# Output stage reworked: transposed output projection with the bias added on ScalarE, an eight-block load ring, and the residual add moved to GpSimd

A Trainium2 kernel in raw Bass, reviewed for correctness before it was run.

## The reference

~~~python
import numpy as np
import jax
import jax.numpy as jnp
def _softmax(x, axis=-1):
    return jax.nn.softmax(x, axis=axis)
def _gelu(x):
    return jax.nn.gelu(x, approximate=True)
def _silu(x):
    return jax.nn.silu(x)
def _sigmoid(x):
    return jax.nn.sigmoid(x)
def _layernorm(x, axis=-1, eps=1e-05):
    m = jnp.mean(x, axis=axis, keepdims=True)
    v = jnp.var(x, axis=axis, keepdims=True)
    return (x - m) / jnp.sqrt(v + eps)
def _scatter_add(tgt, idx, src, axis=0):
    return tgt.at[idx].add(src)
def _segment_sum(src, seg, n):
    return jax.ops.segment_sum(src, seg, n)
kernel_name = 'mk_recurrent_d1_jaxref_r4_9406a7'
def setup_inputs(seed: int=0):
    np.random.seed(seed)
    _w = jnp.asarray
    def _L0_attn_setup():
        import jax, jax.numpy as jnp
        import numpy as np
        import math
        EMBED_DIM = 256
        NUM_HEADS = 16
        HEAD_DIM = EMBED_DIM // NUM_HEADS
        key = jax.random.key(seed)
        ks = jax.random.split(key, 5)
        B, S, D = (2, 512, EMBED_DIM)
        s = 1.0 / math.sqrt(D)
        x = jax.random.normal(ks[0], (B, S, D), dtype=jnp.float32)
        W_qkv = jax.random.normal(ks[1], (3 * D, D), dtype=jnp.float32) * s
        b_qkv = jax.random.normal(ks[2], (3 * D,), dtype=jnp.float32) * 0.01
        W_out = jax.random.normal(ks[3], (D, D), dtype=jnp.float32) * s
        b_out = jax.random.normal(ks[4], (D,), dtype=jnp.float32) * 0.01
        return {'x': x, 'W_qkv': W_qkv, 'b_qkv': b_qkv, 'W_out': W_out, 'b_out': b_out}
    _L0_attn_in = _L0_attn_setup()
    def _L0_ffn_setup():
        import jax, jax.numpy as jnp
        import numpy as np
        B, S, H = (2, 1024, 256)
        I = 128
        E = 8
        TOPK = 2
        NGROUP = 2
        TOPK_GROUP = 1
        ROUTED_SCALE = 1.0
        def _silu(x):
            return x * jax.nn.sigmoid(x)
        key = jax.random.key(seed)
        ks = jax.random.split(key, 9)
        def w(k, shape, s=0.05):
            return jax.random.normal(k, shape, dtype=jnp.float32) * s
        return {'hidden_states': jax.random.normal(ks[0], (B, S, H), dtype=jnp.float32), 'router_weight': w(ks[1], (E, H)), 'correction_bias': w(ks[2], (E,)), 'w_gate': w(ks[3], (E, H, I)), 'w_up': w(ks[4], (E, H, I)), 'w_down': w(ks[5], (E, I, H)), 'sw_gate': w(ks[6], (H, I)), 'sw_up': w(ks[7], (H, I)), 'sw_down': w(ks[8], (I, H))}
    _L0_ffn_in = _L0_ffn_setup()
    _d = {'L0_attn_x': _L0_attn_in['x'], 'L0_attn_W_qkv': _L0_attn_in['W_qkv'], 'L0_attn_b_qkv': _L0_attn_in['b_qkv'], 'L0_attn_W_out': _L0_attn_in['W_out'], 'L0_attn_b_out': _L0_attn_in['b_out'], 'L0_ffn_router_weight': _L0_ffn_in['router_weight'], 'L0_ffn_correction_bias': _L0_ffn_in['correction_bias'], 'L0_ffn_w_gate': _L0_ffn_in['w_gate'], 'L0_ffn_w_up': _L0_ffn_in['w_up'], 'L0_ffn_w_down': _L0_ffn_in['w_down'], 'L0_ffn_sw_gate': _L0_ffn_in['sw_gate'], 'L0_ffn_sw_up': _L0_ffn_in['sw_up'], 'L0_ffn_sw_down': _L0_ffn_in['sw_down']}
    _x0 = _d['L0_attn_x']
    _d['L0_attn_x'] = jax.random.normal(jax.random.fold_in(jax.random.key(seed), 1), (4, 2048, 256), dtype=_x0.dtype)
    del _x0
    return _d
def reference(L0_attn_x, L0_attn_W_qkv, L0_attn_b_qkv, L0_attn_W_out, L0_attn_b_out, L0_ffn_router_weight, L0_ffn_correction_bias, L0_ffn_w_gate, L0_ffn_w_up, L0_ffn_w_down, L0_ffn_sw_gate, L0_ffn_sw_up, L0_ffn_sw_down):
    def _L0_attn_ref(x, W_qkv, b_qkv, W_out, b_out):
        import jax, jax.numpy as jnp
        import numpy as np
        import math
        EMBED_DIM = 256
        NUM_HEADS = 16
        HEAD_DIM = EMBED_DIM // NUM_HEADS
        B, S, D = x.shape
        H, Hd = (NUM_HEADS, HEAD_DIM)
        slopes = jnp.power(2.0, 8.0 * jnp.arange(0, -H, -1, dtype=jnp.float32) / H)
        qkv = x @ W_qkv.T + b_qkv
        qkv = qkv.reshape(B, S, 3, H, Hd).transpose(2, 0, 3, 1, 4)
        q, k, v = (qkv[0], qkv[1], qkv[2])
        scores = jnp.einsum('bhqd,bhkd->bhqk', q, k) / math.sqrt(Hd)
        pos = jnp.arange(S)
        rel = jnp.abs(pos[None, :] - pos[:, None]).astype(jnp.float32)
        bias = -slopes[:, None, None] * rel
        probs = jax.nn.softmax(scores + bias[None], axis=-1)
        out = jnp.einsum('bhqk,bhkd->bhqd', probs, v)
        out = out.transpose(0, 2, 1, 3).reshape(B, S, D)
        return out @ W_out.T + b_out
    def _L0_ffn_ref(hidden_states, router_weight, correction_bias, w_gate, w_up, w_down, sw_gate, sw_up, sw_down):
        import jax, jax.numpy as jnp
        import numpy as np
        B, S, H = (2, 1024, 256)
        I = 128
        E = 8
        TOPK = 2
        NGROUP = 2
        TOPK_GROUP = 1
        ROUTED_SCALE = 1.0
        def _silu(x):
            return x * jax.nn.sigmoid(x)
        b, s, h = hidden_states.shape
        x = hidden_states.reshape(-1, h)
        logits = x @ router_weight.T
        scores = jax.nn.sigmoid(logits)
        scores_for_choice = scores + correction_bias[None, :]
        e_per_g = E // NGROUP
        group_scores = jax.lax.top_k(scores_for_choice.reshape(-1, NGROUP, e_per_g), 2)[0].sum(-1)
        group_idx = jax.lax.top_k(group_scores, TOPK_GROUP)[1]
        group_mask = jax.nn.one_hot(group_idx, NGROUP, dtype=scores.dtype).sum(1)
        score_mask = jnp.repeat(group_mask, e_per_g, axis=1)
        masked = jnp.where(score_mask > 0, scores_for_choice, 0.0)
        topk_idx = jax.lax.top_k(masked, TOPK)[1]
        topk_w = jnp.take_along_axis(scores, topk_idx, axis=1)
        topk_w = topk_w / (topk_w.sum(-1, keepdims=True) + 1e-20)
        topk_w = topk_w * ROUTED_SCALE
        comb = (jax.nn.one_hot(topk_idx, E, dtype=x.dtype) * topk_w[..., None]).sum(1)
        g = jnp.einsum('th,ehi->tei', x, w_gate)
        u = jnp.einsum('th,ehi->tei', x, w_up)
        y = jnp.einsum('tei,eih->teh', _silu(g) * u, w_down)
        routed = jnp.einsum('teh,te->th', y, comb).reshape(b, s, h)
        shared = _silu(hidden_states @ sw_gate) * (hidden_states @ sw_up) @ sw_down
        return routed + shared
    x = L0_attn_x
    xn = _layernorm(x, axis=-1)
    s = _L0_attn_ref(xn, L0_attn_W_qkv, L0_attn_b_qkv, L0_attn_W_out, L0_attn_b_out)
    g = _silu(_L0_ffn_ref(xn, L0_ffn_router_weight, L0_ffn_correction_bias, L0_ffn_w_gate, L0_ffn_w_up, L0_ffn_w_down, L0_ffn_sw_gate, L0_ffn_sw_up, L0_ffn_sw_down))
    x = x + s * g
    return x
_drawn_inputs = setup_inputs
def setup_inputs(seed=0):
    import zlib
    import numpy as np
    out = dict(_drawn_inputs(seed))
    spreads = {}
    factors = {'L0_attn_b_qkv': 35.608,
     'L0_attn_b_out': 44.359,
     'L0_ffn_correction_bias': 14.972,
     'L0_ffn_router_weight': 3.602}
    for name, (base, spread) in spreads.items():
        noise = np.random.default_rng([zlib.crc32(name.encode()), seed]).standard_normal(out[name].shape)
        drawn = base * np.exp(spread * noise) if base else spread * noise
        out[name] = jnp.asarray(drawn.astype(out[name].dtype))
    for name, factor in factors.items():
        out[name] = (out[name] * factor).astype(out[name].dtype)
    return out
~~~

## The kernel before

This version passed the check below.

Parts that the change does not touch are left out, as marked.

~~~python
import collections
import itertools
from contextlib import ExitStack
import numpy as np
import concourse.bass as bass
from concourse import mybir
ALU = mybir.AluOpType
ACT = mybir.ActivationFunctionType
AX = mybir.AxisListType
RMAX = bass.bass_isa.ReduceOp.max
F32 = mybir.dt.float32
BF16 = mybir.dt.bfloat16
F16 = mybir.dt.float16
U16 = mybir.dt.uint16
I32 = mybir.dt.int32
P = 128
B, S, D = 4, 2048, 256
H, HD = 16, 16
E, I = 8, 128
NE = E + 1
BH = B * H
DC = D // P
TB = 512
NBLK = B * S // TB
BPB = S // TB
TT = TB // P
KT = S // P
PAIRS = 6
RB = 12
RC = 3
RS = 13
R0 = RS + RC
ROWS = R0 + PAIRS * HD
DEPTH = 4
TILES = 2 * KT
RING = 3
SLOTS = 2
TILE_IN = 256
TILES_IN = 2 * B * S // TILE_IN + E
SLOTS_IN = TILES_IN * TILE_IN
WGU = 2 * DC * I
WROW = WGU + D
FF_FROM, FF_TO = 82, 328
NUMBER = 16
SORT_FROM, SORT_TO = 22, 74
ROUTE_FROM = 64
PREFIX_AT = 86
ORDER_AT = (350, 356)
FF_PARTS = {"turn": (0, 0), "take": (0, 1), "gate": (1, 0), "up": (2, 0), "tanh": (2, 1), "hid": (2, 2), "down": (3, 0), "y": (3, 1)}
MIX_FROM, MIX_TO = 333, 393
BIAS = 1 + 3 * HD
STEEP = 3
XS = 2.0 ** 11
VW = 32
EXPERTS = (E, *range(E))
LIFT = 32.0
LEAST_RECIP, MOST_RECIP = 2.0 ** -100, 2.0 ** 48
QUARTER_AT, EXTREMES_AT, DIVIDE_AT = (3, 4, 5, 6), 7, 14
TURN_K_AT = 13
QS = 2.0 ** 9
SCORE = QS * QS * HD ** 0.5
SLOPE_AT, POS_AT = 2.0 ** 15, 2.0 ** 5
SHIFT_AT_Q, SHIFT_AT_K = 2.0 ** 8, 2.0 ** 12
HALF = 64
REACH = (192, 256, 256, 384, 512, 704, 960, 1344)
UNDER = 72.0
SUMS = HD + 1
# ... lines 68 to 146 left out
def constants():
# ... lines 148 to 185 left out
    return {
# ... lines 187 to 189 left out
        "slopes": np.tile(slope[None], (P, 1)),
# ... lines 191 to 193 left out
        "lower": np.tile(low.reshape(1, E, E), (P, 1, 1)),
# ... lines 195 to 199 left out
        "spread": as_bf16(np.tile(np.ascontiguousarray(np.transpose(head_of, (2, 1, 0))).reshape(1, H, DC * P), (3, 1, 1))).reshape(3 * H, DC * P),
        "head_sum": as_bf16(head_sum),
        "decay": decay,
        "starts": np.tile(np.arange(TILES_IN, dtype=np.float32)[None] * TILE_IN, (P, 1)),
        "ids": np.tile(np.arange(B * S, dtype=np.float32).reshape(NBLK * TT, P).T[:, :, None], (1, 1, NUMBER)),
# ... lines 205 to 209 left out
class Room:
    def __init__(self, nc, ctx, tag, keep):
        self.nc, self.ctx, self.tag, self.held = nc, ctx, tag, keep["held"]
    def sb(self, name, shape, dt=F32):
        return self.ctx.enter_context(self.nc.sbuf_tensor(f"{name}_{self.tag}", shape, dt))
    def ps(self, name, shape, dt=F32):
        return self.ctx.enter_context(self.nc.psum_tensor(f"{name}_{self.tag}", shape, dt))
    def sem(self, name):
        handle = self.nc.alloc_semaphore(name=f"{name}_{self.tag}")
# ... lines 219 to 231 left out
def tokens_stage(nc, a, keep):
    gate_all = keep["gate_all"]
    with ExitStack() as ctx:
# ... lines 235 to 280 left out
        T = r.ps("T", [P, DC, TB])
        GU = r.ps("GU", [P, 4, TB])
        VY = r.ps("VY", [P, 2, TB])
        SIZE_AT, SCALE_AT, SPLIT_AT = 1, 5, 6
        AHEAD = 5
        shared_at = lambda j: GU if j + 1 < NBLK else T
        PRODUCTS = [(c, w, x) for c in range(DC) for w, x in ((0, 0), (0, 1), (1, 0))]
        ORDER = (2, 3, 0, 1)
# ... lines 289 to 339 left out
        PIECES = [(c, n) for c in range(DC) for n in range(2)]
# ... lines 341 to 348 left out
        ALL_LOADED = 16 * len(loads)
# ... lines 350 to 354 left out
        with nc.Block() as block:
# ... lines 356 to 529 left out
            def _(pool):
                nc.gpsimd.memset(zero, 0.0).then_inc(zeroed, 1)
                pool.wait_ge(zeroed, 1)
                def top_of(n, lo, hi):
                    nc.gpsimd.partition_all_reduce(power[:, lo:hi], peak[:, lo:hi], P, RMAX).then_inc(topped, 1)
                pool.wait_ge(peaked, 1)
                top_of(0, 0, 3)
                for j in range(NBLK):
# ... lines 538 to 540 left out
                    for k, m in enumerate(ORDER):
                        pool.wait_ge(part1, 4 * j + k + 1)
                        nc.gpsimd.tensor_tensor(parts[:, k, 1, :], qk[:, m, :], parts[:, k, 0, :],
                                                ALU.subtract).then_inc(part2, 1)
                    if j == 0:
                        pool.dma_start(keep["order"].rearrange("(p k) o -> p (k o)", p=P), zero).then_inc(zeros_out, 16)
            @block.scalar
            def _(act):
                def high(n, dst, src):
                    nc.scalar.activation(dst, src, ACT.Copy, scale=scale[:, n:n + 1]).then_inc(w_high, 1)
                def size(dst, src):
                    nc.scalar.activation(dst, src, ACT.Abs).then_inc(sized, 1)
# ... lines 553 to 558 left out
                def high_experts(k):
                    c, n = PIECES[k]
                    act.wait_ge(scaled, 2)
                    high(3, w_gu[:, 0, c, n, 0:E, :], raw_gu[:, c, n, 0:E, :])
                def root(j):
# ... lines 564 to 576 left out
                def take_logits(j):
                    act.wait_ge(logit_mm, j + 1)
                    nc.scalar.activation(logits[:, j * TT:(j + 1) * TT, :].rearrange("p t e -> p (t e)"), GU[:, 3, 0:TT * E],
                                         ACT.Copy, scale=undo[:, 1:2]).then_inc(logit_out, 1)
                def take_xT(j):
                    act.wait_ge(turned, j + 1)
                    if j > 1:
                        act.wait_ge(gu_mm, j - 1)
                    for c in range(DC):
                        nc.scalar.activation(xT[:, j % 2, 0, c, :], T[:, c, :], ACT.Copy, scale=XS).then_inc(xT_high, 1)
                def gated(j):
                    act.wait_ge(gu_mm, j + 1)
                    if j > 0:
                        act.wait_ge(down_mm, j)
                    nc.scalar.activation(hid[:], shared_at(j)[:, 0, :], ACT.Silu, scale=undo[:, 2:3]).then_inc(silu, 1)
                def take_v(j):
                    act.wait_ge(v_mm, j + 1)
# ... lines 594 to 599 left out
                def shift_of(j):
# ... lines 601 to 603 left out
                    nc.scalar.activation(shift[HALF:HALF + H, :], GU[HALF:HALF + H, 2, :], ACT.Identity, bias=lift[HALF:HALF + H, :],
                                         scale=SHIFT_AT_Q / SCORE).then_inc(shift_ready, 1)
                def warm_up():
                    nc.scalar.activation(spare[:], one[:], ACT.Silu)
# ... lines 608 to 616 left out
                size(size_s.rearrange("p (c n i) -> p c n i", c=DC, n=2), raw_gu[:, :, :, E, :])
                act.wait_ge(scaled, 1)
                high(0, w_qkv[:, 0], raw_qkv)
                high(1, w_r[:, 0], raw_r)
# ... lines 621 to 653 left out
            def _(dve):
# ... lines 655 to 661 left out
                def scales(lo, hi, n):
# ... lines 663 to 669 left out
                    if n == 0:
                        once(last)
                        last = v.tensor_scalar(undo_q[:], undo[:, 0:1], QS, None, ALU.mult)
                    last.then_inc(scaled, 1)
                def low_part(n, w, raw):
                    dve.wait_ge(w_high, n + 1)
                    v.scalar_tensor_tensor(out=w[:, 1], in0=raw, scalar=scale[:, n:n + 1], in1=w[:, 0],
                                           op0=ALU.mult, op1=ALU.subtract).then_inc(w_low, 1)
                def peak_experts(k):
                    dve.wait_ge(sized_e, k + 1)
# ... lines 680 to 683 left out
                def low_experts(k):
                    c, n = PIECES[k]
                    dve.wait_ge(w_high, 4 + k)
                    v.scalar_tensor_tensor(out=w_gu[:, 1, c, n, 0:E, :], in0=raw_gu[:, c, n, 0:E, :], scalar=scale[:, 3:4],
                                           in1=w_gu[:, 0, c, n, 0:E, :], op0=ALU.mult, op1=ALU.subtract).then_inc(w_low, 1)
                def ln_stats(j):
                    ln.begin(j)
# ... lines 691 to 699 left out
                def ln_apply(j):
                    dve.wait_ge(std_ready, j + 1)
                    if j > 1:
                        dve.wait_ge(turned, j - 1)
                        dve.wait_ge(xn_stored[j % 2], 16 * (j // 2))
                    ln(v.reciprocal(rstd[:], std[:]))
# ... lines 706 to 723 left out
                def take_xT(j):
# ... lines 725 to 730 left out
                    ins.then_inc(xT_low, 1)
                def gated(j):
                    dve.wait_ge(silu, j + 1)
                    v.scalar_tensor_tensor(out=hid[:], in0=shared_at(j)[:, 1, :], scalar=undo[:, 2:3], in1=hid[:],
# ... lines 735 to 750 left out
                v.scalar_tensor_tensor(out=w_gu[:, 1, :, :, E, :], in0=raw_gu[:, :, :, E, :], scalar=scale[:, 2:3],
                                       in1=w_gu[:, 0, :, :, E, :], op0=ALU.mult, op1=ALU.subtract).then_inc(w_low, 1)
                ln_stats(1)
                ln_apply(1)
                dve.wait_ge(loaded, ALL_LOADED)
                v.tensor_scalar(b_qk[:], b_qk[:], QS, None, ALU.mult).then_inc(biased, 1)
                dve.wait_ge(biased, 1)
# ... lines 758 to 784 left out
                v.tensor_copy(gate_all[:, (NBLK - 1) * TT:NBLK * TT, :].rearrange("p t d -> p (t d)"), VY[:].rearrange("p a n -> p (a n)"))
def store_head(engine, keep, n, sems):
    par, width = n % 2, block_of(n % H)
    weighted = keep["weighted"].rearrange("(n r) s -> n r s", r=HD)
    dst = weighted[n].rearrange("r (j g c) -> r g j c", g=BPB, c=width)
    line = keep["sums"][n + H:n + H + 1, :].rearrange("o (j g c) -> o g j c", g=BPB, c=width)
    for g in range(BPB):
        rows = keep["out"][par][VW * g:VW * g + SUMS, :]
        engine.dma_start(dst[:, g], rows[0:HD].rearrange("r (j c) -> r j c", c=width)).then_inc(sems[par], 16)
        engine.dma_start(line[:, g], rows[HD:SUMS].rearrange("r (j c) -> r j c", c=width)).then_inc(sems[par], 16)
def store_inverse(engine, keep, b, sem):
    for n in range(3):
        dst = keep["turned"][(3 * b + n) * H:(3 * b + n + 1) * H, :].rearrange("h (e c) -> (h e) c", c=D)
        engine.dma_start(dst, keep["recip_parts"][:, n, :]).then_inc(sem, 16)
def load_block(engine, a, keep, j):
    b, u = divmod(j, BPB)
    cols = slice(u * TB, (u + 1) * TB)
    heads = keep["weighted"].rearrange("(n r) q -> n r q", r=HD)
    for c in range(DC):
        n = b * H + 8 * c
        engine.dma_start(keep["o"][:, u, c, :], heads[n:n + 8, :, cols]).then_inc(keep["block_in"][u], 16)
    rows = a["x"].rearrange("b s d -> (b s) d")[j * TB:(j + 1) * TB, :]
    engine.dma_start(keep["x"][:, u], rows.rearrange("(t p) d -> p t d", p=P)).then_inc(keep["block_in"][u], 16)
def invert(dve, v, keep, b):
    recip, sums, parts, least, most = keep["recip"], keep["sums_in"], keep["recip_parts"], keep["least"], keep["most"]
    at = Steps(dve, keep["inverted"], 6)
    at.begin(b)
    at(v.reciprocal(recip[:], sums[:]))
    v.tensor_tensor(least[:], least[:], recip[:], ALU.min)
# ... lines 814 to 818 left out
    at.end()
def load_head(engine, keep, n):
    par = n % 2
    for dst, stack in ((keep["K"][par], keep["k_stack"]), (keep["Q"][par], keep["q_stack"])):
        rows = stack[n * HALF:(n + 1) * HALF, :]
        for half in range(2):
            engine.dma_start(dst[HALF * half:HALF * (half + 1), :], rows).then_inc(keep["stacks_in"][par], 16)
def load_v(engine, keep, n):
    par = n % 2
    b, h = divmod(n, H)
    v_rows = keep["values"].rearrange("(j p q) k -> j p (q k)", p=P, q=TT)
    src = v_rows[b * BPB:(b + 1) * BPB, :, h * TT * HD:(h + 1) * TT * HD].rearrange("g p k -> p g k")
    engine.dma_start(keep["V_raw"][par][:].rearrange("p (g t) d -> p g (t d)", g=BPB), src).then_inc(keep["v_loaded"][par], 16)
def attend_stage(nc, a, keep):
    CHUNKS, STEPS, AT = plan()
    NC, NS = len(CHUNKS), len(STEPS)
    FOLDS = [0, *itertools.accumulate(len(c.folds) for c in CHUNKS)]
    NF = FOLDS[NC]
    FIRST_CHUNK = [min(i for i, c in enumerate(CHUNKS) if c.head == h) for h in range(H)] + [NC]
    LAST_STEP = [max(i for i, s in enumerate(STEPS) if s.head == h) for h in range(H)]
    READ_AT = [None, *(min(FIRST_CHUNK[h] + 2, FIRST_CHUNK[h + 1] - 1) for h in range(1, H))]
    assert NC % SLOTS == 0 and NS % DEPTH == 0
    ENDS = [*itertools.accumulate(c.width for c in CHUNKS * B)]
    BATCH = ENDS[NC - 1]
    due = lambda first, gap, count, c: min(count, max(0, (ENDS[c] - first) // gap + 1))
    fresh = lambda first, gap, count, c: range(due(first, gap, count, c - 1) if c else 0, due(first, gap, count, c))
    FF_GAPS = [NC * b + st.chunks[0] for b in range(B) for st in STEPS if len(st.chunks) > 1
               and FF_FROM * BATCH <= 100 * ENDS[NC * b + st.chunks[0]] < FF_TO * BATCH]
    ff_gap = lambda n: FF_GAPS[n * len(FF_GAPS) // (4 * TILES_IN)]
    FF_TILES = {part: {ff_gap(4 * i + n) + later: i for i in range(TILES_IN)} for part, (n, later) in FF_PARTS.items()}
    MIX_FIRST, MIX_GAP = MIX_FROM * BATCH // 100, (MIX_TO - MIX_FROM) * BATCH // 100 // (NBLK * TT)
# ... lines 850 to 855 left out
    NT = NBLK * TT
    with ExitStack() as ctx:
        r = Room(nc, ctx, "att", keep)
        Q, V_raw, decay, turn, ident = (keep[n] for n in ("Q", "V_raw", "decay", "turn", "ident"))
        K = [[keep["K"][n], r.sb(f"K{n}_turned", [P, S], F16)] for n in range(2)]
        V = [r.sb(f"V{n}", [P, KT, VW]) for n in range(2)]
# ... lines 862 to 869 left out
        SC = r.ps("SC", [P, SLOTS, 2 * TB])
        O = r.ps("O", [P, 2, TB])
# ... lines 872 to 883 left out
        TY = r.ps("TY", [P, TB])
        GU = r.ps("GU", [P, 2, TILE_IN])
# ... lines 886 to 946 left out
        PRODUCTS = [(c, wp, xp) for c in range(DC) for wp, xp in ((0, 0), (0, 1), (1, 0))]
        w_of = lambda i, part, c, n: w[:, i % 3, 0:WGU].bitcast(F16)[:, ((part * DC + c) * 2 + n) * I:((part * DC + c) * 2 + n + 1) * I]
        with nc.Block() as block:
            @block.sync
            def _(sp):
                def load_sums(b):
                    for par in range(2):
                        sp.wait_ge(o_out[par], 128 * (H // 2) * (b + 1))
                    if b > 0:
                        sp.wait_ge(inverted, 6 * b)
                    sp.dma_start(sums[:], keep["sums"][(b + 1) * H:(b + 2) * H, :].rearrange("h (e c) -> (h e) c", c=D)).then_inc(sums_in, 16)
                def store_recips(b):
                    sp.wait_ge(inverted, 6 * (b + 1))
                    store_inverse(sp, keep, b, recip_out)
                for dst, src in route_loads:
# ... lines 962 to 981 left out
                for n in range(2):
                    sp.dma_start(keep["inverse"][0:3 * H, n, :], keep["turned"][3 * H * n:3 * H * (n + 1), :]).then_inc(keep["inverse_in"][n], 16)
                sp.dma_start(keep["spread"][:].bitcast(U16).rearrange("k c p -> k (c p)"), a["spread"]).then_inc(keep["w_o_in"], 16)
                sp.dma_start(keep["w_o"][:], a["wT_out"].rearrange("(c p) n -> p c n", p=P)).then_inc(keep["w_o_in"], 16)
                sp.wait_ge(mixed, NT)
                for u in range(BPB):
                    load_block(sp, a, keep, u)
                sp.wait_ge(o_out[0], 128 * (BH // 2))
                sp.wait_ge(o_out[1], 128 * (BH // 2 - 1))
            @block.gpsimd
            def _(pool):
                index = lambda ap: bass.IndirectOffsetOnAxis(ap=ap, axis=0)
                def sort_tile(t):
                    pool.wait_ge(expd, sort_at(t))
                    for n in range(2):
                        nc.gpsimd.indirect_dma_start(keep["order"], index(keep["place"][:, n, t:t + 1]), ids[:, t, :], None).then_inc(sorted_out, 16)
                def load_tile(i):
                    if i > 2:
                        pool.wait_ge(ff_down, i - 2)
                    nc.gpsimd.indirect_dma_start(w[:, i % 3, :], None, keep["w_rows"], index(keep["owner"][:, i:i + 1])).then_inc(w_in[i % 3], 16)
                    if i > 1:
                        pool.wait_ge(ff_turned, i - 1)
                    for t in range(2):
                        nc.gpsimd.indirect_dma_start(xs[:, i % 2, t, :], None, keep["xn"], index(row_of[:, t, i:i + 1])).then_inc(xs_in[i % 2], 16)
                def store_tile(i):
                    pool.wait_ge(ff_y, i + 1)
# ... lines 1008 to 1037 left out
            def _(pe):
# ... lines 1039 to 1078 left out
                def prefixes():
# ... lines 1080 to 1082 left out
                    pe.matmul(TY[:], earlier[:], flags, start=True, stop=True)
                    pe.matmul(GU[:].rearrange("p n k -> p (n k)"), every[:], flags, start=True, stop=True).then_inc(prefixed, 1)
                def turn_order(t):
                    pe.wait_ge(order_in, 16 * (t + 1))
                    pe.transpose(TY[:, t * TILES_IN:(t + 1) * TILES_IN], order[:, :, 0], ident[0:TILES_IN, 0:TILES_IN]).then_inc(order_turned, 1)
                def turn_tile(i):
                    pe.wait_ge(xs_in[i % 2], 32 * (i // 2 + 1))
# ... lines 1090 to 1136 left out
            def _(act):
                def gate_tanh(i):
                    act.wait_ge(ff_gu, 2 * i + 2)
                    if i > 0:
                        act.wait_ge(ff_half, i)
                    nc.scalar.activation(th[:], GU[:, 0, :], ACT.Tanh, scale=halve[:, 0:1]).then_inc(ff_tanh, 1)
                for b in range(B):
                    for c, chunk in enumerate(CHUNKS):
                        act.wait_ge(scored, NC * b + c + 1)
                        done = NS * b + chunk.step + 1 - DEPTH
                        if c == STEPS[chunk.step].chunks[0] and done > 0:
                            act.wait_ge(pv, done)
                        start = chunk.runs[0][1]
                        nc.scalar.activation(probs[chunk.step % DEPTH][:, chunk.base:chunk.base + chunk.width],
                                             SC[:, c % SLOTS, start:start + chunk.width], ACT.Exp, scale=1 / SCORE).then_inc(expd, 1)
                        for i in ff_due("tanh", NC * b + c):
                            gate_tanh(i)
            @block.vector
            def _(dve):
# ... lines 1156 to 1158 left out
                def turn_k(n):
                    dve.wait_ge(stacks_in[n % 2], 64 * (n // 2 + 1))
                    v.tensor_scalar(K[n % 2][1][:], K[n % 2][0][:], turn[:], None, ALU.mult).then_inc(k_turned, 1)
                def stage_v(n):
                    dve.wait_ge(v_loaded[n % 2], 16 * (n // 2 + 1))
# ... lines 1164 to 1186 left out
                def take_tile(i):
# ... lines 1188 to 1193 left out
                    v.scalar_tensor_tensor(out=xT[:, 1].rearrange("p c n -> p (c n)"), in0=TY[:], scalar=XS, in1=flat,
                                           op0=ALU.mult, op1=ALU.subtract).then_inc(xT_ready, 1)
                def take_order():
                    dve.wait_ge(order_turned, 2)
                    v.tensor_copy(row_of[:].rearrange("p t i -> p (t i)"), TY[:, 0:2 * TILES_IN]).then_inc(order_ready, 1)
                def gated(i):
                    dve.wait_ge(ff_tanh, i + 1)
                    dve.wait_ge(ff_gu, 2 * i + 2)
# ... lines 1202 to 1376 left out
                            take_y(tile)
                        for tile in mix_due(NC * b + c):
                            mix(tile)
                    if h == H - 1:
                        read_out(n)
def deliver_stage(nc, a, keep, out_dram):
    gate_all, o, x, w_o, inverse, spread = (keep[n] for n in ("gate_all", "o", "x", "w_o", "inverse", "spread"))
    block_in, inverse_in, w_o_in, inverted = keep["block_in"], keep["inverse_in"], keep["w_o_in"], keep["inverted"]
    out, sums, least, most, within = (keep[n] for n in ("out", "sums_in", "least", "most", "within"))
    with ExitStack() as ctx:
        r = Room(nc, ctx, "del", keep)
        b_o = r.sb("b_o", [3, D])
        b_part = r.sb("b_part", [3, D], BF16)
        b_rest = r.sb("b_rest", [3, D])
        b_parts = r.sb("b_parts", [3, D], BF16)
        b_v = r.sb("b_v", [P, DC])
        b_v_wide = r.sb("b_v_wide", [P, DC, 3])
        mark = r.sb("mark", [3, 3])
        ones = r.sb("ones", [P, 1])
        ones_row = r.sb("ones_row", [3, P], BF16)
        fine = r.sb("fine", [P, 1])
        y = r.sb("y", [P, 2, TT, D])
        Z = r.ps("Z", [P, 2, 2, TB])
        PER = r.ps("PER", [P, DC, TB])
        G = r.ps("G", [P, TB])
        loaded = r.sem("loaded")
        widened, carried, summed = r.sem("widened"), r.sem("carried"), r.sem("summed")
        last_out, sums_in, inverse_out = r.sem("last_out"), r.sem("sums_in"), r.sem("inverse_out")
        spread_mm, scaled = r.sem("spread_mm"), r.sem("scaled")
        projected = r.sem("projected")
        gated = r.sem("gated")
        weighed, done = r.sem("weighed"), r.sem("done")
        step, checked, counted = r.sem("step"), r.sem("checked"), r.sem("counted")
        stored = [r.sem(f"stored{n}") for n in range(2)]
        IN = 16 * (DC + 1)
        CHECK_AT = 8
        results = out_dram.rearrange("b s d -> (b s) d")
        block_rows = lambda rows, j: rows[j * TB:(j + 1) * TB, :].rearrange("(t p) d -> p t d", p=P)
        with nc.Block() as block:
            @block.sync
            def _(sp):
                def load_inverse(b):
                    rows = keep["turned"][3 * b * H:3 * (b + 1) * H, :]
                    sp.dma_start(inverse[0:3 * H, b % 2, :], rows).then_inc(inverse_in[b % 2], 16)
                with nc.allow_non_contiguous_dma(reason="256 biases and nine marks, once"):
                    sp.dma_start(b_v[:], a["b_qkv"].rearrange("(c p) -> p c", p=P)[:, 2 * DC:3 * DC]).then_inc(loaded, 16)
                    sp.dma_start(mark[:], a["ident"][0:3, 0:3]).then_inc(loaded, 16)
                sp.dma_start(b_o[:], a["b_out"].rearrange("(o n) -> o n", o=1).broadcast_to([3, D])).then_inc(loaded, 16)
                store_head(sp, keep, BH - 1, [last_out, last_out])
                sp.wait_ge(last_out, 128)
                sp.dma_start(sums[:], keep["sums"][B * H:(B + 1) * H, :].rearrange("h (e c) -> (h e) c", c=D)).then_inc(sums_in, 16)
                for j in range(BPB, NBLK):
                    sp.wait_ge(done, j - BPB + 1)
                    load_block(sp, a, keep, j)
                    if j == BPB + 1:
                        sp.wait_ge(inverted, 6 * B)
                        store_inverse(sp, keep, B - 1, inverse_out)
                    if j == 2 * BPB - 1:
                        sp.wait_ge(spread_mm, BPB)
                        load_inverse(2)
                    if j == 3 * BPB - 1:
                        sp.wait_ge(spread_mm, 2 * BPB)
                        sp.wait_ge(inverse_out, 48)
                        load_inverse(3)
            @block.scalar
            def _(act):
                def store(j):
                    act.wait_ge(done, j + 1)
                    act.dma_start(block_rows(results, j), y[:, j % 2]).then_inc(stored[j % 2], 16)
                for j in range(NBLK):
                    tiles = gate_all[:, j * TT:(j + 1) * TT, :].rearrange("p t d -> p (t d)")
                    nc.scalar.activation(tiles, tiles, ACT.Silu).then_inc(gated, 1)
                    if j >= 2:
                        store(j - 2)
                for j in range(NBLK - 2, NBLK):
                    store(j)
                for u in range(2):
                    act.wait_ge(stored[u], 16 * (NBLK // 2))
            @block.tensor
            def _(pe):
                def spread_inverse(j):
                    b, u = divmod(j, BPB)
                    if j % BPB == 0:
                        pe.wait_ge(inverse_in[b % 2], 16 * (b // 2 + 1))
                    if j > 0:
                        pe.wait_ge(scaled, j)
                    for c in range(DC):
                        mm = pe.matmul(PER[:, c, :], spread[:, c, :], inverse[0:3 * H, b % 2, u * TB:(u + 1) * TB], start=True, stop=True)
                    mm.then_inc(spread_mm, 1)
                def project(j):
                    u = j % BPB
                    pe.wait_ge(scaled, j + 1)
                    if j > 1:
                        pe.wait_ge(weighed, j - 1)
                    for t in range(TT):
                        at = Z[:, j % 2, t // 2, t % 2 * D:(t % 2 + 1) * D]
                        for c in range(DC):
                            pe.matmul(at, o[:, u, c, t * P:(t + 1) * P], w_o[:, c, :], start=(c == 0), stop=False)
                        mm = pe.matmul(at, ones_row[:], b_parts[:], start=False, stop=True)
                    mm.then_inc(projected, 1)
                pe.wait_ge(w_o_in, 32)
                spread_inverse(0)
                pe.wait_ge(widened, 1)
                for c in range(DC):
                    mm = pe.matmul(G[0:3, 0:D], b_v_wide[:, c, :], w_o[:, c, :], start=(c == 0), stop=(c == DC - 1))
                mm.then_inc(carried, 1)
                spread_inverse(1)
                pe.wait_ge(summed, 1)
                for j in range(NBLK):
                    project(j)
                    if j + 2 < NBLK:
                        spread_inverse(j + 2)
                    if j == CHECK_AT:
                        pe.wait_ge(checked, 1)
                        pe.matmul(G[0:1, D:D + 1], fine[:], ones[:], start=True, stop=False)
                        pe.matmul(G[0:1, D:D + 1], within[:], ones[0:H, :], start=False, stop=True).then_inc(counted, 1)
            @block.vector
            def _(dve):
                v = nc.vector
                def scale(j):
                    b, u = divmod(j, BPB)
                    dve.wait_ge(block_in[u], IN * (b + 1))
                    dve.wait_ge(spread_mm, j + 1)
                    v.tensor_tensor(o[:, u], o[:, u], PER[:], ALU.mult).then_inc(scaled, 1)
                def finish(j):
                    u = j % BPB
                    dve.wait_ge(projected, j + 1)
                    dve.wait_ge(gated, j + 1)
                    if j > 1:
                        dve.wait_ge(stored[j % 2], 16 * (j // 2))
                    yy = y[:, j % 2]
                    v.tensor_tensor(yy, Z[:, j % 2].rearrange("p a (b d) -> p (a b) d", d=D),
                                    gate_all[:, j * TT:(j + 1) * TT, :], ALU.mult).then_inc(weighed, 1)
                    dve.wait_ge(weighed, j + 1)
                    v.tensor_tensor(yy, yy, x[:, u], ALU.add).then_inc(done, 1)
                def bias():
                    at = Steps(dve, step, 8)
                    at.begin(0)
                    dve.wait_ge(carried, 1)
                    at(v.tensor_tensor(b_o[:], b_o[:], G[0:3, 0:D], ALU.add))
                    at(v.tensor_copy(b_part[:], b_o[:]))
                    at(v.tensor_tensor(b_o[:], b_o[:], b_part[:], ALU.subtract))
                    at(v.tensor_scalar(b_rest[:], b_part[:], mark[:, 0:1], None, ALU.mult))
                    at(v.tensor_copy(b_part[:], b_o[:]))
                    at(v.tensor_tensor(b_o[:], b_o[:], b_part[:], ALU.subtract))
                    at(v.scalar_tensor_tensor(out=b_rest[:], in0=b_part[:], scalar=mark[:, 1:2], in1=b_rest[:], op0=ALU.mult, op1=ALU.add))
                    at(v.scalar_tensor_tensor(out=b_rest[:], in0=b_o[:], scalar=mark[:, 2:3], in1=b_rest[:], op0=ALU.mult, op1=ALU.add))
                    v.tensor_copy(b_parts[:], b_rest[:]).then_inc(summed, 1)
                    at.end()
                def check():
                    at = Steps(dve, checked_step, 3)
                    at.begin(0)
                    at(v.tensor_scalar(most[:], most[:], MOST_RECIP, None, ALU.is_le))
                    at(v.tensor_scalar(least[:], least[:], LEAST_RECIP, None, ALU.is_ge))
                    at(v.tensor_tensor(least[:], least[:], most[:], ALU.mult))
                    v.tensor_reduce(fine[:], least[:], AX.X, ALU.min).then_inc(checked, 1)
                    at.end()
                checked_step = r.sem("checked_step")
                v.memset(ones[:], 1.0)
                v.memset(ones_row[:], 1.0)
                dve.wait_ge(loaded, 48)
                v.tensor_copy(b_v_wide[:], b_v[:].unsqueeze(2).broadcast_to([P, DC, 3])).then_inc(widened, 1)
                scale(0)
                bias()
                for j in range(NBLK):
                    if j + 1 < NBLK:
                        scale(j + 1)
                    finish(j)
                    if j == 2:
                        dve.wait_ge(sums_in, 16)
                        invert(dve, v, keep, B - 1)
                        check()
                dve.wait_ge(counted, 1)
                v.tensor_scalar(keep["redo"][0:1, :], G[0:1, D:D + 1], P + H - 0.5, None, ALU.is_lt)
def general_tokens_stage(nc, a, keep):
    x_all, gate_all = keep["x_all"], keep["gate_all"]
    with ExitStack() as ctx:
# ... lines 1554 to 1607 left out
        T = r.ps("T", [P, DC, TB])
        GU = r.ps("GU", [P, 4, TB])
        Y = r.ps("Y", [P, 2, TB])
        PRODUCTS = [(c, w, x) for c in range(DC) for w, x in ((0, 0), (0, 1), (1, 0))]
        ORDER = (2, 3, 0, 1)
        SPLIT_AT = {1: 1, 2: 2, 4: 3}
        OWN_AT, STATS_AT, NORM_AT, SHIFT_AT, TURN_AT = 4, 3, 5, 6, 7
# ... lines 1615 to 1673 left out
        ALL_LOADED = 16 * len(loads)
# ... lines 1675 to 1679 left out
        with nc.Block() as block:
            @block.sync
            def _(sp):
# ... lines 1683 to 1705 left out
                with sp.Fori(0, B - 1) as b:
                    for g in range(BPB):
                        sp.wait_ge(turned, b * BPB + g + 1)
                        load_x(b * BPB + g + 1)
                        store_parts(b, g)
                for g in range(BPB):
                    if g < BPB - 1:
                        sp.wait_ge(turned, (B - 1) * BPB + g + 1)
                        load_x((B - 1) * BPB + g + 1)
                    store_parts(B - 1, g)
# ... lines 1716 to 1720 left out
            def _(pe):
# ... lines 1722 to 1731 left out
                def down(j, e):
# ... lines 1733 to 1740 left out
                    mm.then_inc(down_mm, 1)
                def turn(j):
                    pe.wait_ge(xn_ready, j + 1)
                    pe.wait_ge(v_out, j + 1)
                    pe.wait_ge(own_read, j + 1)
                    for c in range(DC):
                        for t in range(TT):
                            mm = pe.transpose(T[:, c, t * P:(t + 1) * P], x[:, t, c * P:(c + 1) * P], ident[:])
                    mm.then_inc(turned, 1)
                def chunks(par, ms):
                    for m in ms:
# ... lines 1752 to 1759 left out
                def body(j, par, last):
# ... lines 1761 to 1773 left out
                    pe.wait_ge(w_low, 2 + DC)
                    pe.wait_ge(loaded, ALL_LOADED)
                    gate_up(j, par, 0)
                    for e in range(1, NE):
# ... lines 1778 to 1801 left out
            def _(pool):
                for n, (lo, hi) in enumerate(((0, 2), (2, 3))):
                    pool.wait_ge(peaked, n + 1)
                    nc.gpsimd.partition_all_reduce(power[:, lo:hi], peak[:, lo:hi], P, RMAX).then_inc(topped, 1)
                def split(j):
                    for k, m in enumerate(ORDER):
                        pool.wait_ge(part1, 4 * j + k + 1)
                        pool.wait_ge(qk_out, 4 * j + k + 1)
                        nc.gpsimd.tensor_tensor(rest[:], qk[:, m, :], parts[:, k % 2, 0, :],
                                                ALU.subtract).then_inc(rest_ready, 1)
                        pool.wait_ge(part2, 4 * j + k + 1)
                        pool.wait_ge(rest_ready, 4 * j + k + 1)
                        nc.gpsimd.tensor_tensor(parts[:, k % 2, 2, :], rest[:], parts[:, k % 2, 1, :],
                                                ALU.subtract).then_inc(part3, 1)
                        pool.wait_ge(part3, 4 * j + k + 1)
                def add_bias(j):
# ... lines 1818 to 2086 left out
LOADS = 16 * 9
def general_attention_stage(nc, a, keep, tag):
    SLOT, BACK = ring_slots()
    with ExitStack() as ctx:
        r = Room(nc, ctx, tag, keep)
        Q = [r.sb(f"Q{n}", [ROWS, S], BF16) for n in range(2)]
        K = [[r.sb(f"K{n}{s}", [ROWS, S], BF16) for s in range(2)] for n in range(2)]
        V_raw = [r.sb(f"V_raw{n}", [P, KT, HD]) for n in range(2)]
        V = [r.sb(f"V{n}", [P, KT, VW]) for n in range(2)]
# ... lines 2096 to 2106 left out
        SC = r.ps("SC", [P, RING, 2, TB])
        O = r.ps("O", [P, 2, TB])
# ... lines 2109 to 2309 left out
def general_maximum_stage(nc, a, keep):
    with ExitStack() as ctx:
        r = Room(nc, ctx, "max", keep)
        Q = r.sb("Q", [ROWS, S], BF16)
        K = [r.sb(f"K{s}", [ROWS, S], BF16) for s in range(2)]
# ... lines 2315 to 2321 left out
        SC = r.ps("SC", [P, BPB, TB])
        T = r.ps("T", [P, TB])
# ... lines 2324 to 2326 left out
        PER = KT + 5
# ... lines 2328 to 2390 left out
def general_output_stage(nc, a, keep, out_dram):
    x_all, gate_all = keep["x_all"], keep["gate_all"]
    with ExitStack() as ctx:
# ... lines 2394 to 2397 left out
        Z = r.ps("Z", [P, 2, 2, TB])
# ... lines 2399 to 2404 left out
        IN = 16 * DC
# ... lines 2406 to 2460 left out
def build(nc, a, out):
    with ExitStack() as ctx:
        scratch = lambda name, shape, dt: nc.dram_tensor(name, shape, dt).ap()
        hold = lambda name, shape, dt=F32: ctx.enter_context(nc.sbuf_tensor(name, shape, dt))
# ... lines 2465 to 2485 left out
        with ExitStack() as fast:
            pass_on = lambda name, shape, dt=F32: fast.enter_context(nc.sbuf_tensor(name, shape, dt))
# ... lines 2488 to 2529 left out
        with nc.If(redo != 0), ExitStack() as inner:
            nc.clear_and_free_semaphores(keep["held"])
            nc.all_engine_barrier()
            keep["x_all"] = inner.enter_context(nc.sbuf_tensor("x_all", [P, NBLK * TT, D], F32))
# ... lines 2534 to 2537 left out
NAMES = {
# ... lines 2539 to 2542 left out
TURNED = {"wT_qkv": "L0_attn_W_qkv", "wT_out": "L0_attn_W_out", "wT_router": "L0_ffn_router_weight"}
def kernel(**inputs):
# ... lines 2545 to 2550 left out
    a = {k: nc.dram_tensor(f"in_{k}", v.shape, mybir.dt.from_np(v.dtype), kind="ExternalInput").ap()
         for k, v in arrays.items()}
    out = nc.dram_tensor("out", (B, S, D), F32, kind="ExternalOutput").ap()
# ... lines 2554 to 2557 left out
~~~

## The change

The output stage now computes the projection with `w_o` stationary and 512 tokens streaming. ScalarE adds the combined bias per partition while it takes the result out of PSUM, and TensorE turns it back to token rows. This replaces the three-way bf16 bias split and its extra matmul for each token tile. A second set of four block buffers lets loads run eight blocks ahead, and GpSimd takes over the residual add from VectorE.

~~~diff
--- before.py
+++ after.py
@@ -795,17 +795,17 @@
 def store_inverse(engine, keep, b, sem):
     for n in range(3):
         dst = keep["turned"][(3 * b + n) * H:(3 * b + n + 1) * H, :].rearrange("h (e c) -> (h e) c", c=D)
         engine.dma_start(dst, keep["recip_parts"][:, n, :]).then_inc(sem, 16)
-def load_block(engine, a, keep, j):
+def load_block(engine, a, keep, j, o, x, block_in):
     b, u = divmod(j, BPB)
     cols = slice(u * TB, (u + 1) * TB)
     heads = keep["weighted"].rearrange("(n r) q -> n r q", r=HD)
     for c in range(DC):
         n = b * H + 8 * c
-        engine.dma_start(keep["o"][:, u, c, :], heads[n:n + 8, :, cols]).then_inc(keep["block_in"][u], 16)
+        engine.dma_start(o[:, c, :], heads[n:n + 8, :, cols]).then_inc(block_in, 16)
     rows = a["x"].rearrange("b s d -> (b s) d")[j * TB:(j + 1) * TB, :]
-    engine.dma_start(keep["x"][:, u], rows.rearrange("(t p) d -> p t d", p=P)).then_inc(keep["block_in"][u], 16)
+    engine.dma_start(x, rows.rearrange("(t p) d -> p t d", p=P)).then_inc(block_in, 16)
 def invert(dve, v, keep, b):
     recip, sums, parts, least, most = keep["recip"], keep["sums_in"], keep["recip_parts"], keep["least"], keep["most"]
     at = Steps(dve, keep["inverted"], 6)
     at.begin(b)
@@ -984,9 +984,9 @@
                 sp.dma_start(keep["spread"][:].bitcast(U16).rearrange("k c p -> k (c p)"), a["spread"]).then_inc(keep["w_o_in"], 16)
                 sp.dma_start(keep["w_o"][:], a["wT_out"].rearrange("(c p) n -> p c n", p=P)).then_inc(keep["w_o_in"], 16)
                 sp.wait_ge(mixed, NT)
                 for u in range(BPB):
-                    load_block(sp, a, keep, u)
+                    load_block(sp, a, keep, u, keep["o"][:, u], keep["x"][:, u], keep["block_in"][u])
                 sp.wait_ge(o_out[0], 128 * (BH // 2))
                 sp.wait_ge(o_out[1], 128 * (BH // 2 - 1))
             @block.gpsimd
             def _(pool):
@@ -1379,35 +1379,38 @@
                             mix(tile)
                     if h == H - 1:
                         read_out(n)
 def deliver_stage(nc, a, keep, out_dram):
-    gate_all, o, x, w_o, inverse, spread = (keep[n] for n in ("gate_all", "o", "x", "w_o", "inverse", "spread"))
-    block_in, inverse_in, w_o_in, inverted = keep["block_in"], keep["inverse_in"], keep["w_o_in"], keep["inverted"]
+    gate_all, w_o, inverse, spread, ident = (keep[n] for n in ("gate_all", "w_o", "inverse", "spread", "ident"))
+    inverse_in, w_o_in, inverted = keep["inverse_in"], keep["w_o_in"], keep["inverted"]
     out, sums, least, most, within = (keep[n] for n in ("out", "sums_in", "least", "most", "within"))
+    AHEAD = 2 * BPB
     with ExitStack() as ctx:
         r = Room(nc, ctx, "del", keep)
-        b_o = r.sb("b_o", [3, D])
-        b_part = r.sb("b_part", [3, D], BF16)
-        b_rest = r.sb("b_rest", [3, D])
-        b_parts = r.sb("b_parts", [3, D], BF16)
+        o_more = r.sb("o_more", [P, BPB, DC, TB])
+        x_more = r.sb("x_more", [P, BPB, TT, D])
+        o = [side[:, u] for side in (keep["o"], o_more) for u in range(BPB)]
+        x = [side[:, u] for side in (keep["x"], x_more) for u in range(BPB)]
+        block_in = [*keep["block_in"], *(r.sem(f"block_in{BPB + u}") for u in range(BPB))]
+        b_o = r.sb("b_o", [P, DC])
         b_v = r.sb("b_v", [P, DC])
-        b_v_wide = r.sb("b_v_wide", [P, DC, 3])
-        mark = r.sb("mark", [3, 3])
+        b_all = r.sb("b_all", [P, DC])
         ones = r.sb("ones", [P, 1])
-        ones_row = r.sb("ones_row", [3, P], BF16)
         fine = r.sb("fine", [P, 1])
+        z = r.sb("z", [P, DC, TB])
         y = r.sb("y", [P, 2, TT, D])
-        Z = r.ps("Z", [P, 2, 2, TB])
+        Z = r.ps("Z", [P, DC, TB])
+        Y = r.ps("Y", [P, 2, TB])
         PER = r.ps("PER", [P, DC, TB])
         G = r.ps("G", [P, TB])
         loaded = r.sem("loaded")
-        widened, carried, summed = r.sem("widened"), r.sem("carried"), r.sem("summed")
+        carried, summed = r.sem("carried"), r.sem("summed")
         last_out, sums_in, inverse_out = r.sem("last_out"), r.sem("sums_in"), r.sem("inverse_out")
         spread_mm, scaled = r.sem("spread_mm"), r.sem("scaled")
-        projected = r.sem("projected")
+        projected, taken, turned = r.sem("projected"), r.sem("taken"), r.sem("turned")
         gated = r.sem("gated")
         weighed, done = r.sem("weighed"), r.sem("done")
-        step, checked, counted = r.sem("step"), r.sem("checked"), r.sem("counted")
+        checked, counted = r.sem("checked"), r.sem("counted")
         stored = [r.sem(f"stored{n}") for n in range(2)]
         IN = 16 * (DC + 1)
         CHECK_AT = 8
         results = out_dram.rearrange("b s d -> (b s) d")
@@ -1417,74 +1420,102 @@
             def _(sp):
                 def load_inverse(b):
                     rows = keep["turned"][3 * b * H:3 * (b + 1) * H, :]
                     sp.dma_start(inverse[0:3 * H, b % 2, :], rows).then_inc(inverse_in[b % 2], 16)
-                with nc.allow_non_contiguous_dma(reason="256 biases and nine marks, once"):
+                def load(j):
+                    load_block(sp, a, keep, j, o[j % AHEAD], x[j % AHEAD], block_in[j % AHEAD])
+                with nc.allow_non_contiguous_dma(reason="512 biases, once"):
                     sp.dma_start(b_v[:], a["b_qkv"].rearrange("(c p) -> p c", p=P)[:, 2 * DC:3 * DC]).then_inc(loaded, 16)
-                    sp.dma_start(mark[:], a["ident"][0:3, 0:3]).then_inc(loaded, 16)
-                sp.dma_start(b_o[:], a["b_out"].rearrange("(o n) -> o n", o=1).broadcast_to([3, D])).then_inc(loaded, 16)
+                    sp.dma_start(b_o[:], a["b_out"].rearrange("(c p) -> p c", p=P)).then_inc(loaded, 16)
                 store_head(sp, keep, BH - 1, [last_out, last_out])
+                for j in range(BPB, AHEAD):
+                    load(j)
                 sp.wait_ge(last_out, 128)
                 sp.dma_start(sums[:], keep["sums"][B * H:(B + 1) * H, :].rearrange("h (e c) -> (h e) c", c=D)).then_inc(sums_in, 16)
-                for j in range(BPB, NBLK):
-                    sp.wait_ge(done, j - BPB + 1)
-                    load_block(sp, a, keep, j)
-                    if j == BPB + 1:
+                for j in range(AHEAD, NBLK):
+                    sp.wait_ge(done, j - AHEAD + 1)
+                    load(j)
+                    if j == AHEAD + 2:
+                        sp.wait_ge(spread_mm, BPB)
+                        load_inverse(2)
                         sp.wait_ge(inverted, 6 * B)
                         store_inverse(sp, keep, B - 1, inverse_out)
-                    if j == 2 * BPB - 1:
-                        sp.wait_ge(spread_mm, BPB)
-                        load_inverse(2)
-                    if j == 3 * BPB - 1:
+                    if j == AHEAD + 5:
                         sp.wait_ge(spread_mm, 2 * BPB)
                         sp.wait_ge(inverse_out, 48)
                         load_inverse(3)
+            @block.gpsimd
+            def _(pool):
+                for j in range(NBLK):
+                    yy = y[:, j % 2]
+                    pool.wait_ge(weighed, j + 1)
+                    pool.wait_ge(block_in[j % AHEAD], IN * (j // AHEAD + 1))
+                    nc.gpsimd.tensor_tensor(yy, yy, x[j % AHEAD], ALU.add).then_inc(done, 1)
             @block.scalar
             def _(act):
+                def gate(j):
+                    tiles = gate_all[:, j * TT:(j + 1) * TT, :].rearrange("p t d -> p (t d)")
+                    nc.scalar.activation(tiles, tiles, ACT.Silu).then_inc(gated, 1)
+                def take(j, n):
+                    act.wait_ge(projected, DC * j + n + 1)
+                    if j > 0:
+                        act.wait_ge(turned, DC * (j - 1) + n + 1)
+                    nc.scalar.activation(z[:, n], Z[:, n], ACT.Identity, bias=b_all[:, n:n + 1], scale=1.0).then_inc(taken, 1)
                 def store(j):
                     act.wait_ge(done, j + 1)
                     act.dma_start(block_rows(results, j), y[:, j % 2]).then_inc(stored[j % 2], 16)
+                gate(0)
+                gate(1)
+                act.wait_ge(summed, 1)
                 for j in range(NBLK):
-                    tiles = gate_all[:, j * TT:(j + 1) * TT, :].rearrange("p t d -> p (t d)")
-                    nc.scalar.activation(tiles, tiles, ACT.Silu).then_inc(gated, 1)
-                    if j >= 2:
-                        store(j - 2)
-                for j in range(NBLK - 2, NBLK):
-                    store(j)
+                    for n in range(DC):
+                        take(j, n)
+                    if j + 2 < NBLK:
+                        gate(j + 2)
+                    if j > 0:
+                        store(j - 1)
+                store(NBLK - 1)
                 for u in range(2):
                     act.wait_ge(stored[u], 16 * (NBLK // 2))
             @block.tensor
             def _(pe):
                 def spread_inverse(j):
                     b, u = divmod(j, BPB)
-                    if j % BPB == 0:
+                    if u == 0:
                         pe.wait_ge(inverse_in[b % 2], 16 * (b // 2 + 1))
                     if j > 0:
                         pe.wait_ge(scaled, j)
                     for c in range(DC):
                         mm = pe.matmul(PER[:, c, :], spread[:, c, :], inverse[0:3 * H, b % 2, u * TB:(u + 1) * TB], start=True, stop=True)
                     mm.then_inc(spread_mm, 1)
                 def project(j):
-                    u = j % BPB
                     pe.wait_ge(scaled, j + 1)
-                    if j > 1:
-                        pe.wait_ge(weighed, j - 1)
-                    for t in range(TT):
-                        at = Z[:, j % 2, t // 2, t % 2 * D:(t % 2 + 1) * D]
+                    for n in range(DC):
+                        if j > 0:
+                            pe.wait_ge(taken, DC * (j - 1) + n + 1)
                         for c in range(DC):
-                            pe.matmul(at, o[:, u, c, t * P:(t + 1) * P], w_o[:, c, :], start=(c == 0), stop=False)
-                        mm = pe.matmul(at, ones_row[:], b_parts[:], start=False, stop=True)
-                    mm.then_inc(projected, 1)
+                            mm = pe.matmul(Z[:, n, :], w_o[:, c, n * P:(n + 1) * P], o[j % AHEAD][:, c, :], start=(c == 0), stop=(c == DC - 1))
+                        mm.then_inc(projected, 1)
+                def turn(j):
+                    if j > 0:
+                        pe.wait_ge(weighed, j)
+                    for n in range(DC):
+                        pe.wait_ge(taken, DC * j + n + 1)
+                        for t in range(TT):
+                            at = t % 2 * D + n * P
+                            mm = pe.transpose(Y[:, t // 2, at:at + P], z[:, n, t * P:(t + 1) * P], ident[:])
+                        mm.then_inc(turned, 1)
                 pe.wait_ge(w_o_in, 32)
                 spread_inverse(0)
-                pe.wait_ge(widened, 1)
-                for c in range(DC):
-                    mm = pe.matmul(G[0:3, 0:D], b_v_wide[:, c, :], w_o[:, c, :], start=(c == 0), stop=(c == DC - 1))
+                pe.wait_ge(loaded, 32)
+                for n in range(DC):
+                    for c in range(DC):
+                        mm = pe.matmul(G[:, n:n + 1], w_o[:, c, n * P:(n + 1) * P], b_v[:, c:c + 1], start=(c == 0), stop=(c == DC - 1))
                 mm.then_inc(carried, 1)
                 spread_inverse(1)
-                pe.wait_ge(summed, 1)
                 for j in range(NBLK):
                     project(j)
+                    turn(j)
                     if j + 2 < NBLK:
                         spread_inverse(j + 2)
                     if j == CHECK_AT:
                         pe.wait_ge(checked, 1)
@@ -1493,37 +1524,19 @@
             @block.vector
             def _(dve):
                 v = nc.vector
                 def scale(j):
-                    b, u = divmod(j, BPB)
-                    dve.wait_ge(block_in[u], IN * (b + 1))
+                    dve.wait_ge(block_in[j % AHEAD], IN * (j // AHEAD + 1))
                     dve.wait_ge(spread_mm, j + 1)
-                    v.tensor_tensor(o[:, u], o[:, u], PER[:], ALU.mult).then_inc(scaled, 1)
+                    v.tensor_tensor(o[j % AHEAD], o[j % AHEAD], PER[:], ALU.mult).then_inc(scaled, 1)
                 def finish(j):
-                    u = j % BPB
-                    dve.wait_ge(projected, j + 1)
+                    dve.wait_ge(turned, DC * (j + 1))
                     dve.wait_ge(gated, j + 1)
                     if j > 1:
                         dve.wait_ge(stored[j % 2], 16 * (j // 2))
                     yy = y[:, j % 2]
-                    v.tensor_tensor(yy, Z[:, j % 2].rearrange("p a (b d) -> p (a b) d", d=D),
+                    v.tensor_tensor(yy, Y[:].rearrange("p a (b d) -> p (a b) d", d=D),
                                     gate_all[:, j * TT:(j + 1) * TT, :], ALU.mult).then_inc(weighed, 1)
-                    dve.wait_ge(weighed, j + 1)
-                    v.tensor_tensor(yy, yy, x[:, u], ALU.add).then_inc(done, 1)
-                def bias():
-                    at = Steps(dve, step, 8)
-                    at.begin(0)
-                    dve.wait_ge(carried, 1)
-                    at(v.tensor_tensor(b_o[:], b_o[:], G[0:3, 0:D], ALU.add))
-                    at(v.tensor_copy(b_part[:], b_o[:]))
-                    at(v.tensor_tensor(b_o[:], b_o[:], b_part[:], ALU.subtract))
-                    at(v.tensor_scalar(b_rest[:], b_part[:], mark[:, 0:1], None, ALU.mult))
-                    at(v.tensor_copy(b_part[:], b_o[:]))
-                    at(v.tensor_tensor(b_o[:], b_o[:], b_part[:], ALU.subtract))
-                    at(v.scalar_tensor_tensor(out=b_rest[:], in0=b_part[:], scalar=mark[:, 1:2], in1=b_rest[:], op0=ALU.mult, op1=ALU.add))
-                    at(v.scalar_tensor_tensor(out=b_rest[:], in0=b_o[:], scalar=mark[:, 2:3], in1=b_rest[:], op0=ALU.mult, op1=ALU.add))
-                    v.tensor_copy(b_parts[:], b_rest[:]).then_inc(summed, 1)
-                    at.end()
                 def check():
                     at = Steps(dve, checked_step, 3)
                     at.begin(0)
                     at(v.tensor_scalar(most[:], most[:], MOST_RECIP, None, ALU.is_le))
@@ -1532,13 +1545,11 @@
                     v.tensor_reduce(fine[:], least[:], AX.X, ALU.min).then_inc(checked, 1)
                     at.end()
                 checked_step = r.sem("checked_step")
                 v.memset(ones[:], 1.0)
-                v.memset(ones_row[:], 1.0)
-                dve.wait_ge(loaded, 48)
-                v.tensor_copy(b_v_wide[:], b_v[:].unsqueeze(2).broadcast_to([P, DC, 3])).then_inc(widened, 1)
                 scale(0)
-                bias()
+                dve.wait_ge(carried, 1)
+                v.tensor_tensor(b_all[:], b_o[:], G[:, 0:DC], ALU.add).then_inc(summed, 1)
                 for j in range(NBLK):
                     if j + 1 < NBLK:
                         scale(j + 1)
                     finish(j)
~~~

## The check

The check is the build for the chip, then a run in the instruction-level simulator with its race detector on. The run must end, and the outputs must be finite and agree with the reference within bounds. The ways it can end:

A. it passes
B. a data race: two accesses to the same memory (SBUF, PSUM or DRAM) that nothing orders, a PSUM bank conflict among them
C. a semaphore race: a wait that different increments can meet, or an increment or clear that is not ordered with a wait and can change what the wait sees
D. deadlock or hang: instructions wait on each other for ever, whether the build finds the cycle, the simulator stops, or the run times out
E. NaN or inf turns up in an output or on the way
F. wrong values: finite, but they differ from the reference by more than the check allows
G. a read of memory that was never written or still holds another tile's data, or an access out of bounds
H. the build refuses the kernel: no space, an operand or instruction that the hardware rules do not allow, or a check of the builder such as low-precision accumulation
I. the chip stops the program with an error

## The review, before the run

**Load ring.** Blocks 0–3 and 8–11 use `keep["o"]`/`keep["x"]`; 4–7 and 12–15 use `o_more`/`x_more`.
- Each block adds 3 × 16 = 48 = `IN`. The waits `IN * (j // AHEAD + 1)` are 48, then 96. The first 48 for blocks 0–3 come from the attend stage on the same semaphores.
- A refill waits `done >= j - AHEAD + 1`. `done` follows `weighed`, `turned`, `taken` and `projected` of block j−8, and GpSimd's own read of x. So both halves are free, and no later increment can meet an earlier wait.
- Loads 4–7 go out before `sp.wait_ge(last_out, 128)`. They read batch 1 heads, covered by the `o_out` waits that end attend. Batch 3 is loaded at j ≥ 12, after `last_out` (8 DMAs × 16).

**Z and z.** `project(j)` half n waits `taken >= 2(j-1)+n+1`, so ScalarE has finished with that Z bank. `take` waits `projected >= 2j+n+1` and, for z, `turned >= 2(j-1)+n+1`. The increments of `projected` and `turned` sit inside the n loop, so each gives two per block. The halves are separate banks, so PE on one and ScalarE on the other do not collide.

**Y.** It is single-buffered. `turn(j)` waits `weighed >= j`; VectorE reads after `turned >= 2(j+1)`. Several transposes per bank clear only written-bits, not data, and none accumulates. The old Z held two groups per bank in the same way.

**PER, G.** `spread_inverse(j)` still waits `scaled >= j`. The new G columns are read after `carried`; the later check matmul into that bank waits `checked`, which VectorE raises after that read. PSUM is 2+2+2+1 = 7 banks.

**Bias.** `loaded` reaches 32 from two DMAs and PE waits for it. VectorE reads `b_o` after `carried`, which PE raises after that wait, so the order is transitive. `b_o[p,c]` is `b_out[128c+p]`, matching output partition p of half n. G is `W_out @ b_v` in the same layout. ScalarE waits `summed`.

**Layout.** `z[:, n, t*P:...]` transposes to `Y[:, t//2, (t%2)*256 + n*128]`. The rearrangement `p a (b d) -> p (a b) d` gives t = 2a+b, matching `gate_all`. All is fp32, and the identity turn carries values unchanged.

**y.** VectorE writes after `stored[j%2] >= 16*(j//2)`. GpSimd adds after `weighed`, ScalarE stores after `done`, and each slot ends at 16 × 8.

**Deadlock.**
- PE runs project 0, turn 0, spread 2, project 1. VectorE runs scale 1, finish 0, scale 2. Spread j+2 needs `scaled >= j+2`, which scale(j+1) gives before finish(j).
- ScalarE takes block j before storing j−1. finish(j+1) needs the store of j−1, which follows only take(j).
- `load_inverse(2)` comes after `done >= 3`, with `spread_mm >= 4`, and is needed by spread 8, issued at PE trip 6.
- `inverted >= 24` comes from VectorE trip 2 and needs only `sums_in`.
- `load_inverse(3)` waits `done >= 6` and `spread_mm >= 8`, and is needed at PE trip 10. There is no cycle.

**Stage boundary.** `o_more` and `x_more` reuse bytes of attend's buffers. `store_head` at the top of deliver already reads `keep["out"]` with no wait of its own, so the end of the previous block must order the engines.

**Least trust: space and lifetime.** New tiles add 16 + 16 + 4 = 36 KiB per partition, and `keep["ident"]` must live until deliver. The allocations are not shown. A rough sum of what is visible is about 134 KiB passed on, plus `decay`, plus about 44 KiB here. The SBUF page of the Trainium skill gives about 208 KiB usable. The attend room (turned K, V, four `probs`) probably takes more than this stage's. `ident` is read from the same `keep` in attend. Net new semaphores are four, a small addition.

**Operands.** No VectorE instruction has two PSUM inputs, GpSimd touches only SBUF, and both strided bias DMAs are inside the allowance.

Chances: A 87, B 3, C 1, D 2, E 1, F 2, G 1, H 3, I 0.

Forecast: A.

## The result

The version passed the check. It also gave the right result on a Trainium2 chip.

## Why

No run with a part left out is shown, so the reasons below come from the code. The slips named are not run.

**Half-block counts.** `projected`, `taken` and `turned` each rise twice per block, because `mm.then_inc(projected, 1)`, `mm.then_inc(turned, 1)` and the activation in `take` sit inside or run once per `n`. The waits use `DC * j + n + 1`, which matches.

Suppose the `projected` increment stood one level further out. Then `take(0, 1)` would wait for 2 while block 0 gave only 1. In PE order, `project(0)` is followed by `turn(0)` and only later by `project(1)`. `turn(0)` would stop at its second half on `taken >= 2`. ScalarE's `take(0, 1)` would wait for an increment that lies behind that point: a deadlock.

**Y, single-buffered.** `turn(j)` waits `pe.wait_ge(weighed, j)`, and `finish` waits `dve.wait_ge(turned, DC * (j + 1))`. The first wait is not implied by the others. `scale(j)` stands before `finish(j - 1)` on VectorE, so `scaled >= j + 1` says nothing about the read of Y for block j−1. Without that wait, PE could write Y while VectorE read it.

**Z and z.** The halves of Z lie in separate banks, so PE can fill one while ScalarE reads the other. The wait on `taken` in `project` is already covered for j > 0, since `turn(j - 1)` earlier on PE waits for `taken` to reach 2j.

**Eight-block ring.** A refill waits `sp.wait_ge(done, j - AHEAD + 1)`. `done` is raised by GpSimd's add, the last reader of that `x` slot, and it comes after `weighed`, `turned`, `taken` and `projected` of the block, so the `o` slot is free too. Each load adds 3 × 16 = 48, so the two uses of a slot wait for 48 and 96. With the `+ 1` dropped, the load of block 8 could start with no block finished and overwrite block 0.

**Early loads.** Blocks 4 to 7 are now loaded before `sp.wait_ge(last_out, 128)`. They are batch 1. SP's closing waits in attend, 128 × 32 and 128 × 31, cover every head except 63. Head 63 belongs to batch 3, whose blocks start at 12 and are loaded after that wait.

**Bias.** VectorE no longer waits on `loaded` itself. PE waits `pe.wait_ge(loaded, 32)`, both DMAs in full, then raises `carried`, which VectorE waits for before reading `b_o`. A wait for 16 there would not have shown which DMA had landed, so `b_v` or `b_o` could have been read early. The layout agrees: output partition p of half n is column 128n + p, and `b_o` loaded as `"(c p) -> p c"` has the same form.

**Residual add.** GpSimd waits on `weighed` and `block_in`, ScalarE stores after `done`, and VectorE reuses `y` only after `stored`. All operands of the add are in SBUF.

**Not settled.** The build passed, so the tiles and semaphores fit, but the margin is not shown. The ordering between the attend and deliver stages, and the lifetime of `ident`, rest on lines left out. `build` appears to run the general stages under `nc.If(redo != 0)`, though the calls are in lines left out; nothing shown says whether that branch was taken. If it was, the compared output need not be this stage's.

## On a chip

The check's race detector counts a PSUM bank conflict that nothing orders as a race, and found none. On a chip, two engines that meet in one PSUM bank and quadrant are, by the PSUM page of the Trainium skill, reported as an error at the end, and the meeting can also spoil the data. Here the code keeps such accesses apart with semaphores, and the run on a Trainium2 chip gave the right result.

## The review in hindsight

The forecast was right. The deciding step was the count of half-block increments: "The increments of `projected` and `turned` sit inside the n loop, so each gives two per block." Together with the walk through engine order under Deadlock, it covered the main ways the new chain of TensorE, ScalarE, VectorE and GpSimd could stall.

The bias step was also well placed: with VectorE's own wait on `loaded` gone, it followed the order of the read of `b_o` through PE's wait and `carried`.

The space estimate, "about 134 KiB passed on", was a rough sum over allocations mostly left out. The review named it as the least trusted place, and the build settled that the tiles fit.

Two points went unsaid and do not change the forecast. The wait on `taken` in `project` is covered by the preceding `turn`. The `redo` branch could replace this stage's output, so agreement in values alone does not prove this path.

## What to carry to other kernels

When a stage is split into halves handed between engines, count increments per half and check that each `then_inc` sits at the loop level its waits assume. When a ring is deepened, let the refill wait on the last reader of every buffer in the slot, even when that reader has moved to another engine. When an engine's own wait on a load is removed, find the chain of semaphores that still orders its read, and check that the first wait in it asks for the full count of all the DMAs.
